# Layer-norm phase: PSUM banks for the per-node W1 product, the PE's wait before it, and the order of the DVE's statistics and evacuations

A Trainium2 kernel in raw Bass, reviewed for correctness before it was run.

## The reference

~~~python
import numpy as np
import jax
import jax.numpy as jnp
def _softmax(x, axis=-1):
    return jax.nn.softmax(x, axis=axis)
def _gelu(x):
    return jax.nn.gelu(x, approximate=True)
def _silu(x):
    return jax.nn.silu(x)
def _sigmoid(x):
    return jax.nn.sigmoid(x)
def _layernorm(x, axis=-1, eps=1e-05):
    m = jnp.mean(x, axis=axis, keepdims=True)
    v = jnp.var(x, axis=axis, keepdims=True)
    return (x - m) / jnp.sqrt(v + eps)
def _scatter_add(tgt, idx, src, axis=0):
    return tgt.at[idx].add(src)
def _segment_sum(src, seg, n):
    return jax.ops.segment_sum(src, seg, n)
kernel_name = 'mk_gnn_preln_d1_gnn_r8_6da32f'
def setup_inputs(seed: int=0):
    np.random.seed(seed)
    _w = jnp.asarray
    def _rec_inputs():
        import jax
        import jax.numpy as jnp
        _gk = jax.random.key(seed)
        x = -0.0003713 + 1 * jax.random.normal(jax.random.fold_in(_gk, 1), (6250, 256), jnp.float32)
        _s = jax.random.randint(jax.random.fold_in(_gk, 2), (50000,), 0, 6250, jnp.int32)
        _d = jax.random.randint(jax.random.fold_in(_gk, 3), (50000,), 0, 6250, jnp.int32)
        _loop = jnp.arange(6250, dtype=jnp.int32)
        src = jnp.concatenate([_s, _d, _loop])
        dst = jnp.concatenate([_d, _s, _loop])
        _o = jnp.argsort(dst, stable=True)
        src = src[_o]
        dst = dst[_o]
        edge_attr_2 = -0.000414295 + 0.999828 * jax.random.normal(jax.random.fold_in(_gk, 12), (106250, 2), jnp.float32)
        node_vec1 = jax.random.uniform(jax.random.fold_in(_gk, 13), (6250, 1), jnp.float32, 0.0, 0.999957)
        return (x, src, dst, edge_attr_2, node_vec1)
    x, src, dst, edge_attr_2, node_vec1 = _rec_inputs()
    def _L0_gnn_setup():
        import jax, jax.numpy as jnp
        import numpy as np
        N_NODES = 6250
        N_EDGES = 100000
        D = 256
        EPS = 1e-08
        BN_EPS = 1e-05
        key = jax.random.key(seed)
        ks = jax.random.split(key, 11)
        return {'h': jax.random.normal(ks[0], (N_NODES, D), jnp.float32), 'eig': jax.random.normal(ks[1], (N_EDGES, 2), jnp.float32), 'snorm_n': jax.random.uniform(ks[2], (N_NODES, 1), jnp.float32), 'W1': jax.random.normal(ks[3], (2 * D, D), jnp.float32) * (1.0 / np.sqrt(2 * D)), 'b1': jnp.zeros((D,), jnp.float32), 'W2': jax.random.normal(ks[4], (4 * D, D), jnp.float32) * (1.0 / np.sqrt(4 * D)), 'b2': jnp.zeros((D,), jnp.float32), 'gamma': jnp.ones((D,), jnp.float32), 'beta': jnp.zeros((D,), jnp.float32), 'src': jax.random.randint(ks[5], (N_EDGES,), 0, N_NODES, jnp.int64 if jax.config.jax_enable_x64 else jnp.int32), 'dst': jax.random.randint(ks[6], (N_EDGES,), 0, N_NODES, jnp.int64 if jax.config.jax_enable_x64 else jnp.int32)}
    _L0_gnn_all = _L0_gnn_setup()
    _L0_gnn_in = {k: v for k, v in _L0_gnn_all.items() if k in ('W1', 'b1', 'W2', 'b2', 'gamma', 'beta')}
    del _L0_gnn_all
    return {'x': x, 'src': src, 'dst': dst, 'edge_attr_2': edge_attr_2, 'node_vec1': node_vec1, 'L0_gnn_W1': _L0_gnn_in['W1'], 'L0_gnn_b1': _L0_gnn_in['b1'], 'L0_gnn_W2': _L0_gnn_in['W2'], 'L0_gnn_b2': _L0_gnn_in['b2'], 'L0_gnn_gamma': _L0_gnn_in['gamma'], 'L0_gnn_beta': _L0_gnn_in['beta']}
def reference(x, src, dst, edge_attr_2, node_vec1, L0_gnn_W1, L0_gnn_b1, L0_gnn_W2, L0_gnn_b2, L0_gnn_gamma, L0_gnn_beta):
    import jax
    import jax.numpy as jnp
    def _L0_gnn_ref(h, eig, snorm_n, W1, b1, W2, b2, gamma, beta, src, dst):
        import jax, jax.numpy as jnp
        import numpy as np
        N_NODES = 6250
        N_EDGES = 100000
        D = 256
        EPS = 1e-08
        BN_EPS = 1e-05
        n = h.shape[0]
        seg = lambda x: jax.ops.segment_sum(x, dst, num_segments=n)
        z2 = jnp.concatenate([h[src], h[dst]], axis=1)
        e = z2 @ W1 + b1
        deg = seg(jnp.ones((dst.shape[0],), h.dtype))
        mean_agg = seg(e) / jnp.maximum(deg, 1.0)[:, None]
        w = eig[:, 0]
        s = seg(jnp.abs(w)) + EPS
        wn = w / s[dst]
        dir_av = seg(e * jnp.abs(wn)[:, None])
        dir_dx = jnp.abs(seg(e * wn[:, None]) - h)
        hc = jnp.concatenate([h, mean_agg, dir_av, dir_dx], axis=1)
        out = hc @ W2 + b2
        out = out * snorm_n
        mu = out.mean(axis=0)
        var = jnp.mean((out - mu) ** 2, axis=0)
        out = (out - mu) / jnp.sqrt(var + BN_EPS) * gamma + beta
        out = jax.nn.relu(out)
        out = h + out
        return out
    h = jnp.maximum(_layernorm(x, axis=-1), 0.0)
    x = x + _L0_gnn_ref(h, edge_attr_2, node_vec1, L0_gnn_W1, L0_gnn_b1, L0_gnn_W2, L0_gnn_b2, L0_gnn_gamma, L0_gnn_beta, src, dst)
    return x
_drawn_inputs = setup_inputs
def setup_inputs(seed=0):
    import zlib
    import numpy as np
    out = dict(_drawn_inputs(seed))
    spreads = {'L0_gnn_b1': (0.0, 0.292),
     'L0_gnn_b2': (0.0, 0.1),
     'L0_gnn_gamma': (1.0, 0.2),
     'L0_gnn_beta': (0.0, 0.1)}
    factors = {}
    for name, (base, spread) in spreads.items():
        noise = np.random.default_rng([zlib.crc32(name.encode()), seed]).standard_normal(out[name].shape)
        drawn = base * np.exp(spread * noise) if base else spread * noise
        out[name] = jnp.asarray(drawn.astype(out[name].dtype))
    for name, factor in factors.items():
        out[name] = (out[name] * factor).astype(out[name].dtype)
    return out
~~~

## The kernel before

This version passed the check below.

Parts that the change does not touch are left out, as marked.

~~~python
from contextlib import ExitStack
import concourse.bass as bass
from concourse import mybir
F32 = mybir.dt.float32
I32 = mybir.dt.int32
U32 = mybir.dt.uint32
ALU = mybir.AluOpType
ACT = mybir.ActivationFunctionType
AX_X = mybir.AxisListType.X
P = 128
D = 256
HALVES = D // P
SUMS = 3
TILES = 3
WINDOW = 32
GROUPS = 4
RING = GROUPS
UNIT = GROUPS * TILES
WORDS = 6
SRC, DST, REL, ONE = 0, 1, 2, 3
SUPER = 4
SEL = SUMS * WINDOW
LN_EPS = 1e-5
BN_EPS = 1e-5
SUM_EPS = 1e-8
def build(nc, x, src, dst, eig, snorm, W1, b1, W2, b2, gamma, beta, out):
    N = x.shape[0]
    E = src.shape[0]
# ... lines 29 to 33 left out
    NB = 2 * margin
    unit_pairs = units // 2
    PARTS = 2 * GROUPS
    last_nb = N - (unit_pairs * NB - margin)
    full, tail_rows = divmod(N, P)
    supers = full // SUPER
    pairs = supers // 2
    rounds = -(-N // P)
    tile_steps = 1 + 2 * rounds
    EARLY = 2048
    NP = -(-max(N + WINDOW, rounds * P, 6 * SUPER * D) // 16) * 16
    rows_in = -(-slots // P)
    full_rb, rest_rows = divmod(E // P, P)
    tail_edges = E % P
    assert full % (2 * SUPER) == 0 and pairs > 3 and 0 < tail_rows and unit_pairs > 4 and 0 < last_nb <= NB
    assert rows_in == full_rb + 1 and groups <= 512 and HALVES * NB <= 512 and slots * WORDS <= NP
    h_t_dram = nc.dram_tensor("h_t", [HALVES, P, (full + 1) * P], F32).ap()
    a_dram = nc.dram_tensor("a_rows", [N, D], F32).ap()
    xh_dram = nc.dram_tensor("x_plus_h", [N, D], F32).ap()
    rec_dram = nc.dram_tensor("edge_records", [P, slots, WORDS], F32).ap()
    ctx = ExitStack()
    with ctx:
        def sb(name, shape, dt=F32):
            return ctx.enter_context(nc.sbuf_tensor(name, shape, dt))
        def sem(name):
            return ctx.enter_context(nc.semaphore(name))
# ... lines 60 to 90 left out
        h_sb = [lnb[:, k] for k in (2, 3)]
        ht_sb = [lnb[:, k].rearrange("p c n -> p (c n)").rearrange("p (h n) -> p h n", h=HALVES) for k in (4, 5)]
        a_sb = [ring[:, SUPER * k:SUPER * k + SUPER, :] for k in (0, 1)]
        w1a = sel[:, :, :, :, :].rearrange("p a t v n -> p (a t v n)")[:, 0:HALVES * D].rearrange("p (h n) -> p h n", h=HALVES)
        plane = [table[:, v, h, :] for v in range(SUMS) for h in range(HALVES)]
        raw = plane[3]
        raw_n = rows_in * P
        raw_i = [raw[:, k * raw_n:(k + 1) * raw_n].bitcast(I32).rearrange("p (r e) -> p r e", r=rows_in) for k in (0, 1)]
        raw_f = [raw[:, k * raw_n:(k + 1) * raw_n].rearrange("p (r e) -> p r e", r=rows_in) for k in (2, 3, 4)]
        mask = [plane[4][:, k * slots:(k + 1) * slots] for k in range(3)]
        eig_sb = plane[4][:, 3 * slots:3 * slots + 2 * raw_n].rearrange("p (r e) -> p r e", r=rows_in)
        thr_i = plane[4][:, 3 * slots + 2 * raw_n:3 * slots + 2 * raw_n + groups].bitcast(I32)
        iota_i = plane[4][:, 3 * slots + 2 * raw_n + groups:3 * slots + 2 * raw_n + groups + WINDOW].bitcast(I32)
        assert 3 * slots + 2 * raw_n + groups + WINDOW <= NP and 5 * raw_n <= NP
        recs = plane[5][:, 0:slots * WORDS].rearrange("p (t k) -> p t k", k=WORDS)
        STRIDE = NP // 4
        spare = table[:, 1:SUMS, :, :].rearrange("p v h n -> p (v h n)")
        scratch = plane[5][:, D:D + 4 * SUPER * D].rearrange("p (k m) -> p k m", k=4)
        fin_h = [scratch[:, k].rearrange("p (c n) -> p c n", c=SUPER) for k in (0, 1)]
        fin_y = [scratch[:, k].rearrange("p (h n) -> p h n", h=HALVES) for k in (2, 3)]
        done_early = (unit_pairs - 1) * NB - margin
        x_early = done_early >= max(3 * STRIDE + SUPER * D, 5 * SUPER * D)
        def blocks_before_x(s):
            return -(-(s % 4 * STRIDE + SUPER * D + margin) // NB)
        x_order = sorted(range(supers + 1), key=blocks_before_x)
        first_x = [0 if blocks_before_x(s) <= unit_pairs - 3 else 6 if blocks_before_x(s) <= unit_pairs - 2 else PARTS + 2
                   for s in x_order]
        x_at = {}
        for s, first in zip(x_order, first_x):
            g = max([first] + [g + 1 for g in x_at])
            x_at[g + (g == PARTS + 3)] = s
        assert STRIDE >= SUPER * D and supers == 12 or supers < 12
        def fin_x(k, u, n, rows):
            first = (2 * k + u) * STRIDE
            return spare[0:rows, bass.ds(first, n * D)].rearrange("p (c n) -> p c n", c=n)
        mv = [small[:, 8 * u:8 * u + 8].rearrange("p (c k) -> p c k", k=2) for u in (0, 1)]
        std = [small[:, 16 + 4 * u:20 + 4 * u] for u in (0, 1)]
        rstd = [small[:, 24 + 4 * u:28 + 4 * u] for u in (0, 1)]
        shift = [small[:, 32 + 4 * u:36 + 4 * u] for u in (0, 1)]
        count = small[:, 40:42]
        vote = small[:, 42:43]
        ok = small[:, 43:44]
        ok_less_1 = small[:, 44:45]
        beyond = small[:, 45:46]
        bn_mv = small[:, 46:50].rearrange("p (h k) -> p h k", h=HALVES)
        bn_std = small[:, 50:52]
        bn_scale = small[:, 52:54]
        bn_shift = small[:, 54:56]
        stats6 = sb("stats6", [P, SUPER, 6])
        sn_row = sums[SUMS:SUMS + 1, 0:N]
        gen_rows = ring[:, 0, :]
        gen_sel = ring[:, 1:3, :].rearrange("p a n -> p (a n)")[:, 0:SUMS * P].rearrange("p (v n) -> p v n", v=SUMS)
        gen_nodes = ring[:, 3, 0:P]
        gen_rec = rec[:, 0, 0, :]
        bank = [ctx.enter_context(nc.psum_tensor(f"bank{k}", [P, 512], F32)) for k in range(8)]
        group_ps = [bank[0], bank[1]]
        def pick(v, rows):
            return ident[0:rows, v:v + 1].to_broadcast([rows, P])
        b_ps = bank[2][:, 0:HALVES * NB].rearrange("p (h n) -> p h n", h=HALVES)
        deg_bc = bank[3][:, 0:NB]
        abs_bc = bank[3][:, NB:2 * NB]
        w_bc = bank[4][:, 0:NB]
        inv_deg = bank[4][:, NB:2 * NB]
        inv_abs = bank[7][:, 0:NB]
        sn_bc = bank[6][:, 0:NB]
        out_ps = bank[5][:, 0:HALVES * NB].rearrange("p (h n) -> p h n", h=HALVES)
        t_ps = [bank[4 + p][:, :].rearrange("p (c h n) -> p c h n", c=2, h=HALVES) for p in (0, 1)]
        a_ps = [bank[6 + p][:, :].rearrange("p (c n) -> p c n", c=2) for p in (0, 1)]
        waits_carried = sem("waits_carried")
        small_loaded = sem("small_loaded")
        w1a_loaded = sem("w1a_loaded")
        w_loaded = sem("w_loaded")
        edges_cleared = sem("edges_cleared")
        edges_loaded = sem("edges_loaded")
        consts = sem("consts")
        edges_float = sem("edges_float")
        edges_turned = sem("edges_turned")
        edges_copied = sem("edges_copied")
        base_spread = sem("base_spread")
        prep = sem("prep")
        voted = sem("voted")
        vote_sum = sem("vote_sum")
        recs_ready = sem("recs_ready")
        recs_stored = sem("recs_stored")
        flag_ready = sem("flag_ready")
        thresholds = sem("thresholds")
        zeroed = sem("zeroed")
        zeroed2 = sem("zeroed2")
        sums_zeroed = sem("sums_zeroed")
        x_loaded = sems("x_loaded", 2)
        ln_steps = sem("ln_steps")
        var_ready = sem("var_ready")
        std_ready = sem("std_ready")
        scale_ready = sem("scale_ready")
        h_ready = sems("h_ready", 2)
        xh_ready = sems("xh_ready", 2)
        h_turned = [sems(f"h_turned{u}_", 2) for u in (0, 1)]
        ht_copied = [sems(f"ht_copied{u}_", 2) for u in (0, 1)]
        ht_stored = sems("ht_stored", 2)
        ln_back = sems("ln_back", 2)
        fin_h_ready = sems("fin_h_ready", 2)
        a_done = [sems(f"a_done{u}_", 2) for u in (0, 1)]
        a_copied = [sems(f"a_copied{u}_", 2) for u in (0, 1)]
        a_stored = sems("a_stored", 2)
        gen_loaded = sem("gen_loaded")
        gen_gathered = sem("gen_gathered")
        gen_steps = sem("gen_steps")
        gen_sel_ready = sem("gen_sel_ready")
        gen_summed = sem("gen_summed")
        gen_added = sem("gen_added")
        rec_loaded = sems("rec_loaded", 2)
        gathered = sems("gathered", RING)
        sel_steps = sem("sel_steps")
        sel_ready = sem("sel_ready")
        passed = sem("passed")
        added = sem("added")
        blk_loaded = sem("blk_loaded")
        sn_loaded = sem("sn_loaded")
        bc_ready = sem("bc_ready")
        rows_ready = sem("rows_ready")
        b_done = sem("b_done")
        h_used = sem("h_used")
        b_ready = sem("b_ready")
        sn_ready = sem("sn_ready")
        blk_steps = sem("blk_steps")
        val_ready = sem("val_ready")
        diff_ready = sem("diff_ready")
        abs_ready = sem("abs_ready")
        out_done = sem("out_done")
        blk_done = sem("blk_done")
# ... lines 221 to 233 left out
        def all_supers(engine, work, after_first=None):
            for u in (0, 1):
                work(0, u, SUPER, P)
            if after_first:
                after_first()
            with engine.Fori(1, pairs) as k:
                for u in (0, 1):
                    work(k, u, SUPER, P)
            work(pairs, 0, 1, tail_rows)
        def staggered(engine, first, second, after_first=None, after_second=None):
            first(0, 0, SUPER, P)
# ... lines 245 to 251 left out
            second(0, 1, SUPER, P)
            with engine.Fori(1, pairs - 1) as k:
                first(k, 1, SUPER, P)
                second(k, 0, SUPER, P)
                first(k + 1, 0, SUPER, P)
                second(k, 1, SUPER, P)
            k = pairs - 1
            first(k, 1, SUPER, P)
            second(k, 0, SUPER, P)
            first(pairs, 0, 1, tail_rows)
            second(k, 1, SUPER, P)
            second(pairs, 0, 1, tail_rows)
        def before(u, k):
            return (0, k + 1) if u else (1, k)
        def edge_loop(engine, unit, part, before_last=None):
# ... lines 267 to 303 left out
        def _(sp):
# ... lines 305 to 380 left out
            all_supers(sp, store)
            sp.wait_ge(out_stored[0], 16 * (pairs + 1))
            sp.wait_ge(out_stored[1], 16 * pairs)
        @block.gpsimd
        def _(pool):
# ... lines 386 to 404 left out
            def store_a(k, u, n, rows):
                for p in range(2 if n > 1 else 1):
                    pool.wait_ge(a_copied[u][p], k + 1)
                pool.dma_start(super_rows(a_dram, k, u, n, rows), a_sb[u][0:rows, 0:n, :]).then_inc(a_stored[u], 16)
            def store_recs():
                pool.wait_ge(recs_ready, 1)
# ... lines 411 to 422 left out
            zero(5)
            with pool.Fori(2, pairs) as k:
                for u in (0, 1):
                    store_a(k, u, SUPER, P)
            store_a(pairs, 0, 1, tail_rows)
            pool.wait_ge(a_stored[0], 16 * (pairs + 1))
            pool.wait_ge(a_stored[1], 16 * pairs)
            with pool.If(fast(pool) == 0):
                with pool.Fori(0, slots) as t:
# ... lines 432 to 438 left out
                pool.wait_ge(gen_added, slots * rounds + 1)
                pool.wait_ge(gen_steps, slots * tile_steps)
            pool.nop()
            def unit(a, parity, pair, n, work):
                pool.wait_ge(rec_loaded[parity], 16 * (pair + 1))
                for q in range(n):
                    pool.wait_ge(passed, a * GROUPS + q + 1)
                    carry_waits(pool)
                    for t in range(TILES):
                        pool.indirect_dma_start(
                            out=ring[:, q * TILES + t, :], out_offset=None, in_=a_dram,
                            in_offset=bass.IndirectOffsetOnAxis(
                                ap=rec[:, parity, q * TILES + t, SRC:SRC + 1].bitcast(U32), axis=0),
                        ).then_inc(gathered[q], 16)
            edge_loop(pool, unit, lambda p, j, start, w: None)
            pool.wait_ge(fx_loaded, 16 * (supers + 1))
            def scale_again(k, u, n, rows):
                if not (isinstance(k, int) and k == 0):
                    pool.wait_ge(fin_h_ready[u], k)
                m = bass.ds((2 * k + u) * SUPER, n) if n > 1 else slice(full, full + 1)
                pool.tensor_copy(rstd[u][:, 0:n], ln_scale[:, m])
                pool.tensor_copy(shift[u][:, 0:n], ln_shift[:, m]).then_inc(ln_back[u], 1)
            def residual(k, u, n, rows):
                pool.wait_ge(fin_h_ready[u], k + 1)
                to = fin_x(k, u, n, rows)
                pool.tensor_tensor(to, to, fin_h[u][0:rows, 0:n, :], ALU.add).then_inc(xh_ready[u], 1)
            staggered(pool, scale_again, residual)
        @block.tensor
        def _(pe):
            pe.wait_ge(consts, 5)
            def turn_edges():
                fill = 0
                for a in range(3):
                    pe.wait_ge(edges_float, a + 1)
                    for first in range(0, rows_in, 4):
                        if fill >= 4:
                            pe.wait_ge(edges_copied, fill - 3)
                        for r in range(first, min(first + 4, rows_in)):
                            rows = min(P, slots - r * P)
                            last = pe.transpose(bank[fill % 4][:, (r - first) * P:(r - first) * P + rows],
                                                raw_f[a][0:rows, r, :], ident[0:rows, 0:rows])
                        last.then_inc(edges_turned, 1)
                        fill += 1
                pe.wait_ge(edges_copied, fill)
                pe.matmul(bank[0][:, 0:groups], ones[0:1, :], recs[0:1, 0:slots:TILES, DST], start=True, stop=True
                          ).then_inc(base_spread, 1)
            def vote_matmul():
                pe.wait_ge(voted, 1)
                pe.matmul(bank[1][:, 0:1], ones[:, :], vote, start=True, stop=True).then_inc(vote_sum, 1)
            def turn(k, u, n, rows):
                for p in range(2 if n > 1 else 1):
                    pe.wait_ge(h_ready[u], SUPER * k + min(2 * p + 2, n))
                    b, done = before(u, k)
                    pe.wait_ge(ht_copied[b][p], done)
                    for c in range(min(2, n)):
                        for h in range(HALVES):
                            last = pe.transpose(t_ps[p][:, c, h, 0:rows], h_sb[u][0:rows, 2 * p + c, h * P:(h + 1) * P],
                                                ident[0:rows, 0:rows])
                    last.then_inc(h_turned[u][p], 1)
            def a_product(k, u, n, rows):
                for p in range(2 if n > 1 else 1):
                    pe.wait_ge(ht_copied[u][p], k + 1)
                    b, done = before(u, k)
                    pe.wait_ge(a_copied[b][p], done)
                    for c in range(min(2, n)):
                        m = (2 * p + c) * P
                        for h in range(HALVES):
                            last = pe.matmul(a_ps[p][0:rows, c, :], ht_sb[u][:, h, m:m + rows], w1a[:, h, :],
                                             start=(h == 0), stop=(h == HALVES - 1))
                    last.then_inc(a_done[u][p], 1)
                if isinstance(k, int) and (k, u) == (0, 1):
                    vote_matmul()
            pe.wait_ge(w1a_loaded, 16)
            staggered(pe, turn, a_product, after_first=turn_edges)
            pe.wait_ge(w_loaded, 32)
            with pe.If(fast(pe) == 0):
                with pe.Fori(0, slots) as t:
                    pe.wait_ge(gen_gathered, 16 * (t + 1))
                    carry_waits(pe)
                    with pe.Fori(0, rounds) as r:
                        pe.wait_ge(gen_sel_ready, t * rounds + r + 1)
                        for h in range(HALVES):
                            pe.matmul(bank[h][:, 0:SUMS * P], gen_rows[:, h * P:(h + 1) * P],
                                      gen_sel[:, :, :].rearrange("p v n -> p (v n)"), start=True, stop=True)
                        pe.matmul(bank[2][0:SUMS, 0:P], gen_rec[:, ONE:ONE + SUMS], gen_sel[:, 0, :],
                                  start=True, stop=True).then_inc(gen_summed, 1)
                pe.wait_ge(gen_added, slots * rounds + 1)
            pe.nop()
            pe.sem_inc(passed, RING)
            def sum_group(a, parity, q):
                g = a * GROUPS + q
                ps = group_ps[q % 2]
                pe.wait_ge(added, g)
                pe.wait_ge(sel_ready, g + 1)
                pe.wait_ge(gathered[q], 16 * TILES * (a + 1))
                for t in range(TILES):
                    for h in range(HALVES):
                        pe.matmul(ps[:, h * SEL:(h + 1) * SEL], ring[:, q * TILES + t, h * P:(h + 1) * P],
                                  sel[:, q % 2, t, :, :].rearrange("p v n -> p (v n)"),
                                  start=(t == 0 and h == 0), stop=(t == TILES - 1), skip_group_check=True)
                    last = pe.matmul(ps[0:SUMS, HALVES * SEL:HALVES * SEL + WINDOW],
                                     rec[:, parity, q * TILES + t, ONE:ONE + SUMS],
                                     sel[:, q % 2, t, 0, :], start=False, stop=(t == TILES - 1), skip_group_check=True)
                last.then_inc(passed, 1)
            def product(p, j, start, w):
                nodes = bass.ds(start, w)
                if p == 0:
                    pe.wait_ge(blk_loaded, 16 * j + 16)
                    if not (isinstance(j, int) and j == 0):
                        pe.wait_ge(b_ready, j)
                if p < 2:
                    for h in range(HALVES):
                        last = pe.matmul(b_ps[:, p, 0:w], w1b[:, h, p * P:(p + 1) * P], h_blk[:, h, 0:w],
                                         start=(h == 0), stop=(h == HALVES - 1), skip_group_check=True)
                if p == 1:
                    last.then_inc(b_done, 1)
                if p == 2:
                    pe.wait_ge(rows_ready, j + 1)
                    if not (isinstance(j, int) and j == 0):
                        pe.wait_ge(diff_ready, j)
                        pe.wait_ge(sn_ready, j)
                    for v, to in enumerate((deg_bc, abs_bc, w_bc)):
                        pe.matmul(to[:, 0:w], pick(v, SUMS), sums[0:SUMS, nodes], start=True, stop=True,
                                  skip_group_check=True)
                    for v, to in enumerate((inv_deg, inv_abs)):
                        pe.matmul(to[:, 0:w], pick(v, 2), inv_rows[:, 0:w], start=True, stop=True,
                                  skip_group_check=True)
                    pe.matmul(sn_bc[:, 0:w], pick(SUMS, SUMS + 1), sums[0:SUMS + 1, nodes], start=True, stop=True,
                              skip_group_check=True).then_inc(bc_ready, 1)
                inputs = [h_blk[:, :, 0:w]] + [table[:, v, :, nodes] for v in range(SUMS)]
# ... lines 569 to 591 left out
            def turn_back(k, u, n, rows):
                pe.wait_ge(y_ready[u], k + 1)
                pe.wait_ge(fin_ready[u], k)
                for c in range(n):
                    for h in range(HALVES):
                        m = c * P if n > 1 else 0
                        last = pe.transpose(bank[2 * u + c // 2][0:rows, (c % 2) * D + h * P:(c % 2) * D + (h + 1) * P],
                                            fin_y[u][:, h, m:m + rows], ident[:, :])
                last.then_inc(y_turned[u], 1)
            all_supers(pe, turn_back)
        @block.scalar
        def _(act):
            act.dma_start(w1a, W1[0:D, :].rearrange("(k p) n -> p k n", p=P)).then_inc(w1a_loaded, 16)
            def load_rest():
                for w, to in ((W1[D:2 * D, :], w1b), (W2, w2)):
# ... lines 607 to 609 left out
            def take_edges():
# ... lines 611 to 617 left out
                for word in (SRC, DST, ONE + 2):
                    for first in range(0, rows_in, 4):
                        m = min(4 * P, slots - first * P)
                        act.wait_ge(edges_turned, fill + 1)
                        to = recs[:, first * P:first * P + m, word]
                        act.activation(to.bitcast(I32) if word == SRC else to, bank[fill % 4][:, 0:m], ACT.Copy
                                       ).then_inc(edges_copied, 1)
                        fill += 1
# ... lines 626 to 634 left out
            def keep(k, u, n, rows):
                halves = range(2 if n > 1 else 1)
                act.wait_ge(ht_stored[u], 16 * k)
                for p in halves:
                    act.wait_ge(h_turned[u][p], k + 1)
                    if n > 1:
                        to = ht_sb[u][:, :, 2 * p * P:(2 * p + 2) * P].rearrange("p h (c n) -> p c h n", c=2)
                        act.activation(to, t_ps[p], ACT.Copy).then_inc(ht_copied[u][p], 1)
                    else:
                        act.activation(ht_sb[u][:, :, 0:rows], t_ps[p][:, 0, :, 0:rows], ACT.Copy).then_inc(ht_copied[u][p], 1)
                for p in halves:
                    act.wait_ge(ht_copied[u][p], k + 1)
# ... lines 647 to 649 left out
                else:
                    to = h_t_dram[:, :, full * P:full * P + rows]
                act.dma_start(to.rearrange("h p n -> p h n"), ht_sb[u][:, :, 0:(n * P if n > 1 else rows)]
                              ).then_inc(ht_stored[u], 16)
            act.wait_ge(consts, 5)
            staggered(act, normal, keep, after_second=take_edges)
            act.wait_ge(zeroed, 3)
            for u in (0, 1):
                act.wait_ge(ht_stored[u], 16 * (pairs + 1 - u))
                act.wait_ge(a_done[u][0], pairs + 1 - u)
            act.activation(sums[0:SUMS, EARLY:NP], table[0:SUMS, 0, 0, EARLY:NP], ACT.Copy).then_inc(sums_zeroed, 1)
            act.wait_ge(sums_zeroed, 2)
# ... lines 662 to 675 left out
            def some_again(n):
                for s in left[0:n]:
# ... lines 678 to 681 left out
                    else:
                        normal_again(pairs, 0, 1, tail_rows)
                del left[0:n]
            def part(p, j, start, w):
# ... lines 686 to 726 left out
            some_again(len(left))
            with act.Fori(1, pairs) as k:
                for u in (0, 1):
                    activate(k, u, SUPER, P)
            activate(pairs, 0, 1, tail_rows)
        @block.vector
        def _(dve):
# ... lines 734 to 739 left out
            def take_records():
# ... lines 741 to 743 left out
                dve.scalar_tensor_tensor(out=recs[:, :, ONE + 1], in0=recs[:, :, ONE + 2], scalar=-1.0,
                                         in1=recs[:, :, ONE + 2], op0=ALU.mult, op1=ALU.max)
                dve.wait_ge(base_spread, 1)
                link(dve.tensor_tensor(recs[:, :, REL].rearrange("p (g t) -> p g t", t=TILES),
                                       recs[:, :, DST].rearrange("p (g t) -> p g t", t=TILES),
                                       bank[0][:, 0:groups].unsqueeze(2).to_broadcast([P, groups, TILES]), ALU.subtract))
            def test_window():
                link(dve.tensor_single_scalar(mask[0], rel, 0.0, ALU.is_ge))
                link(dve.scalar_tensor_tensor(out=mask[1], in0=rel, scalar=float(WINDOW - 1), in1=mask[0],
                                              op0=ALU.is_le, op1=ALU.mult))
                link(dve.tensor_reduce(count[:, 0:1], mask[1], AX_X, ALU.add))
            def cast_votes():
                dve.wait_ge(thresholds, 2 if groups > paired else 1)
                link(dve.tensor_copy(mask[0][:, 0:groups], thr_i[:, 0:groups]))
                link(dve.tensor_tensor(mask[2][:, 0:groups], mask[0][:, 0:groups], bank[0][:, 0:groups], ALU.is_le))
                link(dve.tensor_reduce(count[:, 1:2], mask[2][:, 0:groups], AX_X, ALU.add))
                dve.tensor_tensor(vote, count[:, 0:1], count[:, 1:2], ALU.add).then_inc(voted, 1)
            def set_flag():
                dve.wait_ge(vote_sum, 1)
                link(dve.tensor_single_scalar(ok, bank[1][:, 0:1], float(E + P * groups), ALU.is_equal))
                dve.tensor_copy(flag[:, :], ok).then_inc(flag_ready, 1)
                link(dve.tensor_single_scalar(ok_less_1, ok, -1.0, ALU.add))
                link(dve.tensor_single_scalar(beyond, ok_less_1, float(-N), ALU.mult))
                base_f = recs[0:1, 0:slots:TILES, DST]
                dve.tensor_scalar(bases[:, 0:units, :], base_f[:, 0:units * GROUPS].rearrange("p (i q) -> p i q", q=GROUPS),
                                  ok[0:1, :], beyond[0:1, :], ALU.mult, ALU.add)
                if rest:
                    dve.tensor_scalar(bases[:, units, 0:rest], base_f[:, units * GROUPS:groups],
                                      ok[0:1, :], beyond[0:1, :], ALU.mult, ALU.add)
                dve.tensor_scalar(rel, rel, ok, ok_less_1, ALU.mult, ALU.add).then_inc(recs_ready, 1)
            def statistics(k, u, n, rows):
                s = 2 * k + u
                dve.wait_ge(x_loaded[u], 16 * (k + 1))
                for c in range(n):
                    last = dve.bn_stats(stats6[0:rows, c, :], x_sb[u][0:rows, c, :])
                last.then_inc(ln_steps, 1)
                dve.wait_ge(ln_steps, 2 * s + 1)
                carry_waits(dve)
                for c in range(n):
                    last = dve.bn_aggr(mv[u][0:rows, c, :], stats6[0:rows, c, :])
                last.then_inc(var_ready, 1)
                dve.wait_ge(std_ready, s + 1)
                dve.reciprocal(rstd[u][0:rows, 0:n], std[u][0:rows, 0:n]).then_inc(ln_steps, 1)
                dve.wait_ge(ln_steps, 2 * s + 2)
                dve.wait_ge(var_ready, s + 1)
                dve.scalar_tensor_tensor(out=shift[u][0:rows, 0:n], in0=mv[u][0:rows, 0:n, 0], scalar=-1.0,
                                         in1=rstd[u][0:rows, 0:n], op0=ALU.mult, op1=ALU.mult).then_inc(scale_ready, 1)
                m = bass.ds(s * SUPER, n) if n > 1 else slice(full, full + 1)
                dve.tensor_copy(ln_scale[0:rows, m], rstd[u][0:rows, 0:n])
                dve.wait_ge(scale_ready, s + 1)
                dve.tensor_copy(ln_shift[0:rows, m], shift[u][0:rows, 0:n])
            dve.wait_ge(consts, 5)
            dve.memset(ln_scale[:, :], 0.0)
            dve.memset(ln_shift[:, :], 0.0).then_inc(prep, 1)
            chained[0] += 1
            dve.wait_ge(prep, 1)
            def keep_a(k, u, n, rows):
                m = min(2, n)
                if not (isinstance(k, int) and k == 0):
                    dve.wait_ge(a_stored[u], 16 * k)
                for p in range(2 if n > 1 else 1):
                    dve.wait_ge(a_done[u][p], k + 1)
                    dve.tensor_copy(a_sb[u][0:rows, 2 * p:2 * p + m, :], a_ps[p][0:rows, 0:m, :]).then_inc(a_copied[u][p], 1)
            statistics(0, 0, SUPER, P)
            statistics(0, 1, SUPER, P)
            statistics(1, 0, SUPER, P)
            take_records()
            keep_a(0, 0, SUPER, P)
            test_window()
            statistics(1, 1, SUPER, P)
            cast_votes()
            keep_a(0, 1, SUPER, P)
            statistics(2, 0, SUPER, P)
            set_flag()
            keep_a(1, 0, SUPER, P)
            statistics(2, 1, SUPER, P)
            keep_a(1, 1, SUPER, P)
            with dve.Fori(3, pairs) as k:
                for u in (0, 1):
                    statistics(k, u, SUPER, P)
                    keep_a(k - 1, u, SUPER, P)
            statistics(pairs, 0, 1, tail_rows)
            keep_a(pairs - 1, 0, SUPER, P)
            keep_a(pairs - 1, 1, SUPER, P)
            keep_a(pairs, 0, 1, tail_rows)
            for u in (0, 1):
                dve.wait_ge(ht_stored[u], 16 * (pairs + 1 - u))
                dve.wait_ge(a_done[u][0], pairs + 1 - u)
                dve.wait_ge(a_done[u][1], pairs)
            dve.memset(sums[0:SUMS, 0:EARLY], 0.0).then_inc(sums_zeroed, 1)
            dve.wait_ge(sums_zeroed, 2)
            dve.wait_ge(zeroed, 3)
            dve.wait_ge(zeroed2, 3)
            with dve.If(fast(dve) == 0):
                dve.sem_inc(gen_added, 1)
                with dve.Fori(0, slots) as t:
                    for m in range(P // WINDOW):
                        last = dve.tensor_single_scalar(gen_nodes[:, m * WINDOW:(m + 1) * WINDOW], nodes_iota[:, :],
                                                        float(m * WINDOW), ALU.add)
                    last.then_inc(gen_steps, 1)
                    dve.wait_ge(gen_loaded, 16 * (t + 1))
                    carry_waits(dve)
                    with dve.Fori(0, rounds) as r:
                        n = t * rounds + r
                        dve.wait_ge(gen_steps, t * tile_steps + 2 * r + 1)
                        dve.tensor_scalar(gen_sel[:, 0, :], gen_nodes, gen_rec[:, DST:DST + 1], None, ALU.is_equal
                                          ).then_inc(gen_steps, 1)
                        dve.wait_ge(gen_steps, t * tile_steps + 2 * r + 2)
                        dve.tensor_scalar(gen_sel[:, 2, :], gen_sel[:, 0, :], gen_rec[:, ONE + 2:ONE + 3], None, ALU.mult)
                        dve.tensor_scalar(gen_sel[:, 1, :], gen_sel[:, 0, :], gen_rec[:, ONE + 1:ONE + 2], None, ALU.mult
                                          ).then_inc(gen_sel_ready, 1)
                        dve.tensor_single_scalar(gen_nodes, gen_nodes, float(P), ALU.add).then_inc(gen_steps, 1)
                        dve.wait_ge(gen_summed, n + 1)
                        nodes = bass.ds(r * P, P)
                        for h in range(HALVES):
                            dve.tensor_tensor(table[:, :, h, nodes], table[:, :, h, nodes],
                                              bank[h][:, 0:SUMS * P].rearrange("p (v n) -> p v n", v=SUMS), ALU.add)
                        dve.tensor_tensor(sums[0:SUMS, nodes], sums[0:SUMS, nodes], bank[2][0:SUMS, 0:P], ALU.add
                                          ).then_inc(gen_added, 1)
                        dve.wait_ge(gen_added, n + 2)
            dve.nop()
            dve.sem_inc(added, 1)
            base_regs = [[dve.alloc_register(f"base{u}_{q}") for q in range(GROUPS)] for u in (0, 1)]
            def window(parity, q):
                return dve.snap(base_regs[parity][q], min_val=0, max_val=N)
            def select(a, parity, pair, q):
                g = a * GROUPS + q
                if q == 0:
                    dve.wait_ge(rec_loaded[parity], 16 * (pair + 1))
                dve.wait_ge(passed, g + RING - 1)
                r = rec[:, parity, q * TILES:(q + 1) * TILES, :]
                s = sel[:, q % 2]
                dve.tensor_tensor(s[:, :, 0, :], nodes_iota[:, :].unsqueeze(1).to_broadcast([P, TILES, WINDOW]),
                                  r[:, :, REL:REL + 1].to_broadcast([P, TILES, WINDOW]), ALU.is_equal).then_inc(sel_steps, 1)
                dve.wait_ge(sel_steps, g + 1)
                dve.tensor_tensor(s[:, :, 1:SUMS, :], s[:, :, 0:1, :].to_broadcast([P, TILES, 2, WINDOW]),
                                  r[:, :, ONE + 1:ONE + 3].unsqueeze(3).to_broadcast([P, TILES, 2, WINDOW]),
                                  ALU.mult).then_inc(sel_ready, 1)
            def add(a, q, base):
                g = a * GROUPS + q
                ps = group_ps[q % 2]
                nodes = bass.ds(base, WINDOW)
                dve.wait_ge(passed, g + RING + 1)
                dve.wait_ge(added, g + 1)
                dve.tensor_tensor(table[:, :, :, nodes], table[:, :, :, nodes],
                                  ps[:, 0:HALVES * SEL].rearrange("p (h v n) -> p v h n", h=HALVES, v=SUMS), ALU.add)
                dve.tensor_tensor(sums[0:SUMS, nodes], sums[0:SUMS, nodes],
                                  ps[0:SUMS, HALVES * SEL:HALVES * SEL + WINDOW], ALU.add).then_inc(added, 1)
            STEPS = 9
# ... lines 893 to 970 left out
            def finish(k, u, n, rows):
                dve.wait_ge(xh_ready[u], k + 1)
                dve.wait_ge(y_turned[u], k + 1)
                for c in range(0, n, 2):
                    m = min(2, n)
                    to = fin_x(k, u, n, rows)[:, c:c + m, :]
                    last = dve.tensor_tensor(to, to, bank[2 * u + c // 2][0:rows, 0:m * D].rearrange("p (c n) -> p c n", c=m), ALU.add)
                last.then_inc(fin_ready[u], 1)
            all_supers(dve, finish)
_INS = ["x", "src", "dst", "edge_attr_2", "node_vec1", "L0_gnn_W1", "L0_gnn_b1", "L0_gnn_W2", "L0_gnn_b2",
        "L0_gnn_gamma", "L0_gnn_beta"]
def kernel(**inputs):
# ... lines 983 to 987 left out
    for name in _INS:
        a = np.ascontiguousarray(inputs[name])
        arrays[f"in_{name}"] = a
        args.append(nc.dram_tensor(f"in_{name}", a.shape, mybir.dt.from_np(a.dtype), kind="ExternalInput").ap())
    out = nc.dram_tensor("out", inputs["x"].shape, F32, kind="ExternalOutput").ap()
# ... lines 993 to 997 left out
~~~

## The change

The first phase normalises x, transposes h and multiplies it by the first half of W1, four row tiles at a time. Even and odd supers used to share banks 6 and 7 for that product, so each product waited until the previous super had been copied out. The change gives odd supers banks 2 and 3, which are idle after the edge records are transposed, so a product waits only for the copy of two supers earlier. The DVE then runs its evacuation three supers behind its statistics instead of two, so it waits less on the TensorEngine.

~~~diff
--- before.py
+++ after.py
@@ -154,9 +154,9 @@
         inv_abs = bank[7][:, 0:NB]
         sn_bc = bank[6][:, 0:NB]
         out_ps = bank[5][:, 0:HALVES * NB].rearrange("p (h n) -> p h n", h=HALVES)
         t_ps = [bank[4 + p][:, :].rearrange("p (c h n) -> p c h n", c=2, h=HALVES) for p in (0, 1)]
-        a_ps = [bank[6 + p][:, :].rearrange("p (c n) -> p c n", c=2) for p in (0, 1)]
+        a_ps = [[bank[b + p][:, :].rearrange("p (c n) -> p c n", c=2) for p in (0, 1)] for b in (6, 2)]
         waits_carried = sem("waits_carried")
         small_loaded = sem("small_loaded")
         w1a_loaded = sem("w1a_loaded")
         w_loaded = sem("w_loaded")
@@ -497,14 +497,13 @@
                     last.then_inc(h_turned[u][p], 1)
             def a_product(k, u, n, rows):
                 for p in range(2 if n > 1 else 1):
                     pe.wait_ge(ht_copied[u][p], k + 1)
-                    b, done = before(u, k)
-                    pe.wait_ge(a_copied[b][p], done)
+                    pe.wait_ge(a_copied[u][p], k)
                     for c in range(min(2, n)):
                         m = (2 * p + c) * P
                         for h in range(HALVES):
-                            last = pe.matmul(a_ps[p][0:rows, c, :], ht_sb[u][:, h, m:m + rows], w1a[:, h, :],
+                            last = pe.matmul(a_ps[u][p][0:rows, c, :], ht_sb[u][:, h, m:m + rows], w1a[:, h, :],
                                              start=(h == 0), stop=(h == HALVES - 1))
                     last.then_inc(a_done[u][p], 1)
                 if isinstance(k, int) and (k, u) == (0, 1):
                     vote_matmul()
@@ -802,30 +801,30 @@
                 if not (isinstance(k, int) and k == 0):
                     dve.wait_ge(a_stored[u], 16 * k)
                 for p in range(2 if n > 1 else 1):
                     dve.wait_ge(a_done[u][p], k + 1)
-                    dve.tensor_copy(a_sb[u][0:rows, 2 * p:2 * p + m, :], a_ps[p][0:rows, 0:m, :]).then_inc(a_copied[u][p], 1)
+                    dve.tensor_copy(a_sb[u][0:rows, 2 * p:2 * p + m, :], a_ps[u][p][0:rows, 0:m, :]).then_inc(a_copied[u][p], 1)
             statistics(0, 0, SUPER, P)
             statistics(0, 1, SUPER, P)
             statistics(1, 0, SUPER, P)
             take_records()
             keep_a(0, 0, SUPER, P)
             test_window()
             statistics(1, 1, SUPER, P)
             cast_votes()
+            statistics(2, 0, SUPER, P)
             keep_a(0, 1, SUPER, P)
-            statistics(2, 0, SUPER, P)
             set_flag()
+            statistics(2, 1, SUPER, P)
             keep_a(1, 0, SUPER, P)
-            statistics(2, 1, SUPER, P)
-            keep_a(1, 1, SUPER, P)
             with dve.Fori(3, pairs) as k:
-                for u in (0, 1):
-                    statistics(k, u, SUPER, P)
-                    keep_a(k - 1, u, SUPER, P)
+                statistics(k, 0, SUPER, P)
+                keep_a(k - 2, 1, SUPER, P)
+                statistics(k, 1, SUPER, P)
+                keep_a(k - 1, 0, SUPER, P)
             statistics(pairs, 0, 1, tail_rows)
-            keep_a(pairs - 1, 0, SUPER, P)
-            keep_a(pairs - 1, 1, SUPER, P)
+            for k, u in ((pairs - 2, 1), (pairs - 1, 0), (pairs - 1, 1)):
+                keep_a(k, u, SUPER, P)
             keep_a(pairs, 0, 1, tail_rows)
             for u in (0, 1):
                 dve.wait_ge(ht_stored[u], 16 * (pairs + 1 - u))
                 dve.wait_ge(a_done[u][0], pairs + 1 - u)
~~~

## The check

The check is the build for the chip, then a run in the instruction-level simulator with its race detector on. The run must end, and the outputs must be finite and agree with the reference within bounds. The ways it can end:

A. it passes
B. a data race: two accesses to the same memory (SBUF, PSUM or DRAM) that nothing orders, a PSUM bank conflict among them
C. a semaphore race: a wait that different increments can meet, or an increment or clear that is not ordered with a wait and can change what the wait sees
D. deadlock or hang: instructions wait on each other for ever, whether the build finds the cycle, the simulator stops, or the run times out
E. NaN or inf turns up in an output or on the way
F. wrong values: finite, but they differ from the reference by more than the check allows
G. a read of memory that was never written or still holds another tile's data, or an access out of bounds
H. the build refuses the kernel: no space, an operand or instruction that the hardware rules do not allow, or a check of the builder such as low-precision accumulation
I. the chip stops the program with an error

## The review, before the run

Number the supers s = 2k+u. With N = 6250: full = 48, tail_rows = 106, supers = 12, pairs = 6.

**Banks 2 and 3 (least trust).** Other tenants exist before and after the new use.
- Before: `turn_edges` fills `bank[fill % 4]`. rows_in is 7, so there are 3 × 2 = 6 fills. ACT reads each and increments `edges_copied`. PE executes `pe.wait_ge(edges_copied, fill)` with fill = 6 before leaving `turn_edges`. That call is `after_first`, which precedes `second(0, 1)`, the first product into banks 2 and 3. The new `pe.wait_ge(a_copied[1][p], 0)` at k = 0 is empty, but nothing else is outstanding there. The vote uses banks 0 and 1 and `t_ps` uses 4 and 5.
- After: `b_ps` is bank 2, and `deg_bc`/`abs_bc` are bank 3. `product` at j = 0 waits only on `blk_loaded` before it writes `b_ps`. However, block products run in the edge loop after `sum_group`, which waits on `gathered[q]` and `sel_ready`. Pool gathers only after `pool.wait_ge(a_stored[1], 16 * pairs)`, and those stores waited on `a_copied[1]`. The chain DVE copy, store, gather, PE is therefore complete. The edge loop's body is not shown, so this rests on a product not preceding the first group.
- The general path writes bank 2 only after `gen_gathered` and `gen_sel_ready`.

**WAR on `a_ps[u][p]`.** Product (k,u) overwrites what `keep_a(k-1,u)` reads. `pe.wait_ge(a_copied[u][p], k)` needs exactly that k-th increment. The tail (6,0) needs `a_copied[0][0]` ≥ 6, which `keep_a(5,0)` supplies. RAW goes through `a_done[u][p]` ≥ k+1. Each semaphore has one incrementing engine, so no foreign increment can meet a wait.

**Coverage of `keep_a`.**
- u = 0: k = 0 and 1 in the prologue, 2..4 in the loop (`k - 1`), then 5 and 6.
- u = 1: k = 0 in the prologue, 1..3 in the loop (`k - 2`), then 4 and 5.

Each occurs once and in order. In the loop k − 2 ≥ 1 and is not an int, so the wait `a_stored[1]` ≥ 16(k−2) is emitted correctly.

**Deadlock.**
- Statistics(s) needs ACT in normal(s), hence keep(s−2), hence PE turn(s−2).
- PE has by then passed a(s−4), which needs `keep_a(s−6)`. DVE has already done `keep_a(s−4)`.
- `keep_a(s−3)` needs a(s−3), which needs `keep_a(s−5)` and turn(s−2). Both are available.
- Prologue: PE stops in `vote_matmul` after a(1). `voted` comes after statistics 3, which needs only turn(1) and keep(1). Statistics 4 needs turn(2), already issued before a(1). Statistics 5 needs turn(3), which follows the vote.
- Tail: a(4,1) needs `keep_a(3,1)`, done at loop k = 5. a(5,0) needs `keep_a(4,0)`, also done there.

**Other buffers.**
- `ht_sb[u]`: keep(k,u) waits on `h_turned[u][p]`. Turn(k,u) follows a(k−1,u) in PE order, which the dropped wait never supplied.
- `a_sb[u]`: guarded by `a_stored[u]` ≥ 16k, with one store in flight per u.
- `rstd`, `shift`, `std`, `mv`, `stats6`: their statistics-to-ACT handshakes do not change.
- take_records, keep 0, test_window, cast_votes, keep 1, set_flag and keep 2 keep their relative order. Pool's inferences from `a_copied` or `recs_ready` about the edge planes still hold.
- `link` counts on `prep` follow program order. The moved statistics use `ln_steps`, whose thresholds depend on s alone.

**PSUM semantics.** Each c group opens with start at h = 0 and closes before the next opens in that bank, as before. Each product is 2 × 256 fp32, exactly one bank. Stale transpose data is overwritten. The PSUM page of the Trainium skill makes simultaneous access by two engines to one bank and quadrant an error. The waits above are per bank, so such overlap is excluded.

**Numerics and build.** The arithmetic does not change. No storage or semaphores are added. `k - 2` lowers like the earlier `k - 1`.

Chances: A 0.90, B 0.04, C 0.01, D 0.03, E 0.00, F 0.01, G 0.00, H 0.01, I 0.00.

Forecast: A.

## The result

The version passed the check.

## Which parts matter

Each of these was run through the same check:

- the change without its part at lines 158 to 158 (from `a_ps = [bank[6 + p][:, :].rearrange("p (c n) -> p c n", c=2) for p in `) of the kernel before: was refused by the build ("IndexError: too many indices for AP: access pattern is 2-dimensional, but 3 were indexed /   line 466, in build: @block.tensor /   line 511, in _: staggered(pe, turn, a_product, after_first=turn_edges)")
- the change without its part at lines 501 to 502 (from `b, done = before(u, k)`) of the kernel before: passed the check

## Why

The change gives odd supers a second pair of PSUM banks for the W1 product, relaxes the PE's wait to match, and moves the DVE's copies one super later. Write s = 2k+u for a super.

**Reuse of a product bank.** `a_ps[u][p]` is written by the PE in `a_product` and read by the DVE in `keep_a`. With a pair of banks per u, the previous tenant of `a_ps[u][p]` is product (k-1,u). `pe.wait_ge(a_copied[u][p], k)` asks for its copy, since `keep_a` adds one per k. The reverse direction is `dve.wait_ge(a_done[u][p], k + 1)`. Each of these semaphores has one incrementing engine.

The old wait asked for the copy of super s-1. The DVE copies in order of s, so that implies super s-2 is copied as well. The old wait is therefore stricter, and the run that kept it passed. The edit at lines 501 to 502 is a relaxation and is not what keeps the result right. Its danger lies the other way: the new wait with one shared pair of banks would let product s overwrite product s-1 before its copy (not run). The run without line 158 does not test this. It stopped with an IndexError, because `a_ps[u][p]` then indexes into a single access pattern. It shows only that the definition and its uses must change together.

**Taking over banks 2 and 3.** Their earlier tenant is `turn_edges`. The assertion makes rows_in 7, so there are 3 × 2 = 6 fills over banks 0 to 3. The PE leaves through `pe.wait_ge(edges_copied, fill)`, and ACT's loop over three words makes the same six copies. In `staggered`, any call of `after_first` must fall in the lines left out between `first(0, 0, SUPER, P)` and `second(0, 1, SUPER, P)`, the first product into banks 2 and 3. At k = 0 the new wait is empty, so other waits protect ACT's reads: the one on `edges_copied`, and the one on `ht_copied[1][p]`, which ACT raises for super 1 after `take_edges` in its program. With `turn_edges` called after that product, the PE would wait for that keep and ACT in `take_edges` for the transposes, so the program would hang (not run).

**Handing them on.** `b_ps` takes bank 2, and `deg_bc` and `abs_bc` take bank 3. `sum_group` waits on `sel_ready`, which the DVE raises in `select`, after every `keep_a` in its program. It also waits on gathers that the Pool issues after `pool.wait_ge(a_stored[1], 16 * pairs)`. That a `sum_group` precedes the first block product depends on the edge loop, whose body is left out. The pass is consistent with it.

**Every copy once.** For u = 0: k = 0 and 1 in the prologue, 2 to 4 in the loop, then 5 and 6. For u = 1: k = 0 in the prologue, 1 to 3 in the loop, then 4 and 5. Had the loop kept `keep_a(k - 1, 1)`, its first trip would ask for product (2,1). That product waits for `a_copied[1]` to reach 2, and only one copy of odd supers would have been made, so the program would hang (not run).

**The longer lag.** Statistics of s need `std_ready`. ACT comes to that super after keeping s-2, which needs turn s-2, which follows product s-4 on the PE. Under the new wait that product needs copy s-6. Under the old wait it needs copy s-5. Before statistics of s the DVE has made copy s-4, so both fit, and both runs passed. The body of `normal` is left out.

**The vote.** The PE stops in `vote_matmul` after product 1. `cast_votes` follows statistics 3, which need no turn later than turn 1. `set_flag` comes before statistics 5, which need the later turn 3.

**Not settled.** No run takes out the new DVE order alone, and none shows whether the change is faster.

## On a chip

The page "PSUM — Partial Sum Buffer" of the Trainium skill says that two engines in one bank and quadrant at once raise a hardware error on the chip. By the code, the waits keep the PE, ACT and DVE apart in banks 2, 3, 6 and 7, as far as the printed lines go. No chip run is shown, and whether the added overlap saves time is open.

## The review in hindsight

The forecast was right. The deciding step was to treat banks 2 and 3 as having tenants before and after the new use. It closed the earlier side with the six fills against `pe.wait_ge(edges_copied, fill)`. It closed the later side with the chain from copy through store and gather to the PE. It also listed which k each `keep_a` receives and worked out the lag of three supers through ACT and the PE.

It stated openly that the later side rests on a product not preceding the first group, which the left-out edge loop decides.

One comparison was not made. The old wait on super s-1 already covers super s-2, because the DVE copies in order, so the wait edit only loosens a constraint that was sufficient. The run that kept the old wait confirms this. A shorter link on the later side was also available: `sel_ready` comes from the DVE itself, after all its copies.

## What to carry to other kernels

When a double buffer gets its own banks, check three things: the wait for the previous tenant of the same bank, the last reader of whatever used the new banks before, and the first writer that uses them afterwards. A first-trip wait that is empty protects nothing, so some other line must order the earlier tenant.

When copies are moved later in one engine's program, list every index that prologue, loop and tail give, and count how far behind the producers may run. A wait for a more recent copy by an engine that copies in order also covers the older copy, so relaxing it to the older copy is a question of overlap once the banks are separate, provided that no other buffer relied on the stricter wait.
